# A change to a kernel

A Trainium2 kernel in Tile for eight cores. Each change is traced through the code before it is run; then its result is given, and at the end why.

## The reference

~~~python
import numpy as np
import jax
import jax.numpy as jnp
def _softmax(x, axis=-1):
    return jax.nn.softmax(x, axis=axis)
def _gelu(x):
    return jax.nn.gelu(x, approximate=True)
def _silu(x):
    return jax.nn.silu(x)
def _sigmoid(x):
    return jax.nn.sigmoid(x)
def _layernorm(x, axis=-1, eps=1e-05):
    m = jnp.mean(x, axis=axis, keepdims=True)
    v = jnp.var(x, axis=axis, keepdims=True)
    return (x - m) / jnp.sqrt(v + eps)
def _scatter_add(tgt, idx, src, axis=0):
    return tgt.at[idx].add(src)
def _segment_sum(src, seg, n):
    return jax.ops.segment_sum(src, seg, n)
kernel_name = 'mk_adj_resnorm_d4_adj_r2_22e05a'
def setup_float32(seed: int=0):
    np.random.seed(seed)
    _w = jnp.asarray
    def _rec_inputs():
        import jax
        import jax.numpy as jnp
        _gk = jax.random.key(0)
        x = -0.0005207 + 1.001 * jax.random.normal(jax.random.fold_in(_gk, 1), (4096, 128), jnp.float32)
        _w = (1.0 + jnp.arange(4096, dtype=jnp.float32)) ** (-0.5)
        _w = _w / _w.mean()
        _pij = jnp.clip(0.000976562 * _w[:, None] * _w[None, :], 0.0, 1.0)
        _a = jax.random.uniform(jax.random.fold_in(_gk, 2), (4096, 4096)) < _pij
        _a = jnp.logical_or(_a, jnp.eye(4096, dtype=bool))
        _af = _a.astype(jnp.float32)
        _af = _af * jax.random.uniform(jax.random.fold_in(_gk, 3), (4096, 4096), jnp.float32, 0.05, 1)
        adj = _af
        return (x, adj)
    x, adj = _rec_inputs()
    def _L0_gnn_setup():
        import jax, jax.numpy as jnp
        import numpy as np
        key = jax.random.key(0)
        k1, k2, k3, k4 = jax.random.split(key, 4)
        n, in_dim, out_dim = (8192, 128, 128)
        h = jax.random.normal(k1, (n, in_dim), dtype=jnp.float32)
        adj = jax.random.uniform(k2, (n, n), dtype=jnp.float32)
        W_self = jax.random.normal(k3, (in_dim, out_dim), dtype=jnp.float32) * (1.0 / np.sqrt(in_dim))
        W_neigh = jax.random.normal(k4, (in_dim, out_dim), dtype=jnp.float32) * (1.0 / np.sqrt(in_dim))
        return {'h': h, 'adj': adj, 'W_self': W_self, 'W_neigh': W_neigh}
    _L0_gnn_all = _L0_gnn_setup()
    _L0_gnn_in = {k: v for k, v in _L0_gnn_all.items() if k in ('W_self', 'W_neigh')}
    del _L0_gnn_all
    def _L1_gnn_setup():
        import jax, jax.numpy as jnp
        import numpy as np
        N = 8192
        F_IN = 128
        F_OUT = 128
        key = jax.random.key(0)
        k1, k2, k3, k4 = jax.random.split(key, 4)
        features = jax.random.normal(k1, (N, F_IN), dtype=jnp.float32)
        adj = jax.random.uniform(k2, (N, N), dtype=jnp.float32)
        kernel = jax.random.normal(k3, (F_IN, F_OUT), dtype=jnp.float32) * 0.02
        bias = jax.random.normal(k4, (F_OUT,), dtype=jnp.float32) * 0.02
        return {'features': features, 'adj': adj, 'kernel': kernel, 'bias': bias}
    _L1_gnn_all = _L1_gnn_setup()
    _L1_gnn_in = {k: v for k, v in _L1_gnn_all.items() if k in ('kernel', 'bias')}
    del _L1_gnn_all
    def _L2_gnn_setup():
        import jax, jax.numpy as jnp
        import numpy as np
        N = 4096
        D = 128
        key = jax.random.key(0)
        kx, ka, kw1, kw2 = jax.random.split(key, 4)
        x = jax.random.normal(kx, (N, D), dtype=jnp.float32)
        A = jax.random.uniform(ka, (N, N), dtype=jnp.float32)
        s = 0.05
        W1 = jax.random.normal(kw1, (D, D), dtype=jnp.float32) * s
        b1 = jnp.zeros((D,), dtype=jnp.float32)
        W2 = jax.random.normal(kw2, (D, D), dtype=jnp.float32) * s
        b2 = jnp.zeros((D,), dtype=jnp.float32)
        return {'x': x, 'A': A, 'W1': W1, 'b1': b1, 'W2': W2, 'b2': b2}
    _L2_gnn_all = _L2_gnn_setup()
    _L2_gnn_in = {k: v for k, v in _L2_gnn_all.items() if k in ('W1', 'b1', 'W2', 'b2')}
    del _L2_gnn_all
    def _L3_gnn_setup():
        import jax, jax.numpy as jnp
        import numpy as np
        N = 8192
        U = 128
        AVG_DEGREE = 32
        key = jax.random.key(0)
        kx, ka, kw = jax.random.split(key, 3)
        x = jax.random.normal(kx, (N, U), dtype=jnp.float32)
        adj = (jax.random.uniform(ka, (N, N)) < AVG_DEGREE / N).astype(jnp.float32)
        W = jax.random.normal(kw, (U, U), dtype=jnp.float32) * 0.05
        b = jnp.zeros((U,), dtype=jnp.float32)
        return {'x': x, 'adj': adj, 'W': W, 'b': b}
    _L3_gnn_all = _L3_gnn_setup()
    _L3_gnn_in = {k: v for k, v in _L3_gnn_all.items() if k in ('W', 'b')}
    del _L3_gnn_all
    return {'x': x, 'adj': adj, 'L0_gnn_W_self': _L0_gnn_in['W_self'], 'L0_gnn_W_neigh': _L0_gnn_in['W_neigh'], 'L1_gnn_kernel': _L1_gnn_in['kernel'], 'L1_gnn_bias': _L1_gnn_in['bias'], 'L2_gnn_W1': _L2_gnn_in['W1'], 'L2_gnn_b1': _L2_gnn_in['b1'], 'L2_gnn_W2': _L2_gnn_in['W2'], 'L2_gnn_b2': _L2_gnn_in['b2'], 'L3_gnn_W': _L3_gnn_in['W'], 'L3_gnn_b': _L3_gnn_in['b']}
def reference_float32(x, adj, L0_gnn_W_self, L0_gnn_W_neigh, L1_gnn_kernel, L1_gnn_bias, L2_gnn_W1, L2_gnn_b1, L2_gnn_W2, L2_gnn_b2, L3_gnn_W, L3_gnn_b):
    import jax
    import jax.numpy as jnp
    def _L0_gnn_ref(h, adj, W_self, W_neigh):
        import jax, jax.numpy as jnp
        import numpy as np
        deg = jnp.clip(jnp.sum(adj, axis=1, keepdims=True), 1.0)
        h_neigh = adj @ h / deg
        return h @ W_self + h_neigh @ W_neigh
    def _L1_gnn_ref(features, adj, kernel, bias):
        import jax, jax.numpy as jnp
        import numpy as np
        N = 8192
        F_IN = 128
        F_OUT = 128
        xw = features @ kernel
        out = adj @ xw
        return jax.nn.relu(out + bias)
    def _L2_gnn_ref(x, A, W1, b1, W2, b2):
        import jax, jax.numpy as jnp
        import numpy as np
        N = 4096
        D = 128
        h = jax.nn.relu(jnp.matmul(A, jnp.matmul(x, W1)) + b1)
        h = jax.nn.relu(jnp.matmul(A, jnp.matmul(h, W2)) + b2)
        return h
    def _L3_gnn_ref(x, adj, W, b):
        import jax, jax.numpy as jnp
        import numpy as np
        N = 8192
        U = 128
        AVG_DEGREE = 32
        adj = jax.lax.stop_gradient(adj)
        neigh1 = adj @ x
        x1 = jax.nn.swish(neigh1 @ W + b)
        neigh2 = adj @ x1
        x2 = jax.nn.swish(neigh2 @ W + b)
        return x2
    x = _layernorm(x + _L0_gnn_ref(x, adj, L0_gnn_W_self, L0_gnn_W_neigh), axis=-1)
    x = _layernorm(x + _L1_gnn_ref(x, adj, L1_gnn_kernel, L1_gnn_bias), axis=-1)
    x = _layernorm(x + _L2_gnn_ref(x, adj, L2_gnn_W1, L2_gnn_b1, L2_gnn_W2, L2_gnn_b2), axis=-1)
    x = _layernorm(x + _L3_gnn_ref(x, adj, L3_gnn_W, L3_gnn_b), axis=-1)
    return x
_drawn_inputs = setup_float32
def setup_float32(seed=0):
    import zlib
    import numpy as np
    out = dict(_drawn_inputs(seed))
    spreads = {'L2_gnn_b1': (0.0, 0.1), 'L2_gnn_b2': (0.0, 0.1), 'L3_gnn_b': (0.0, 0.1)}
    factors = {}
    for name, (base, spread) in spreads.items():
        noise = np.random.default_rng([zlib.crc32(name.encode()), seed]).standard_normal(out[name].shape)
        drawn = base * np.exp(spread * noise) if base else spread * noise
        out[name] = jnp.asarray(drawn.astype(out[name].dtype))
    for name, factor in factors.items():
        out[name] = (out[name] * factor).astype(out[name].dtype)
    return out
def setup_inputs():
    return {k: jnp.asarray(v).astype(jnp.bfloat16) for k, v in setup_float32(0).items()}
def reference(**inputs):
    out = reference_float32(**{k: v.astype(jnp.float32) for k, v in inputs.items()})
    return jax.tree.map(lambda v: v.astype(jnp.bfloat16), out)
~~~

## The kernel

This version passes the check below.

~~~python
from concourse import mybir
import concourse.bass as bass
from concourse.masks import make_identity
F32 = mybir.dt.float32
BF = mybir.dt.bfloat16
ALU = mybir.AluOpType
ACTF = mybir.ActivationFunctionType
ET = mybir.EngineType
GROUPS = [list(range(8))]
QUARTERS = [(0, 0), (1, 0), (2, 0), (3, 0), (0, 1), (1, 1), (2, 1), (3, 1), (0, 2), (1, 2), (0, 3), (1, 3), (2, 2), (2, 3), (3, 2), (3, 3)]
LOADS = [("A", *e) for e in QUARTERS]
for _before, _load in (((0, 3), ("own",)), ((0, 3), ("W", "L0_gnn_W_self")), ((0, 3), ("W", "L0_gnn_W_neigh")), ((2, 0), ("X", 0)), ((2, 1), ("X", 1)), ((1, 2), ("X", 2)), ((2, 2), ("X", 3))):
    LOADS.insert(LOADS.index(("A", *_before)), _load)
def input_shard_spec():
    return {"adj": (("core_a", "core_b", "hbm"), None)}
def kernel(tc, ins, outs):
    nc = tc.nc
    out = outs[0]
    x, adj = ins["x"], ins["adj"]
    WN = ["L0_gnn_W_neigh", "L1_gnn_kernel", "L2_gnn_W1", "L2_gnn_W2", "L3_gnn_W", "L3_gnn_W"]
    BN = [None, "L1_gnn_bias", "L2_gnn_b1", "L2_gnn_b2", "L3_gnn_b", "L3_gnn_b"]
    with tc.sbuf_pool(name="sb", bufs=1) as pool, tc.psum_pool(name="ps", bufs=1) as pp:
        A = [[pool.tile([128, 1024], BF, name=f"A{t}_{g}") for g in range(4)] for t in range(4)]
        X = pool.tile([128, 8, 2, 256], BF, name="X")
        own = pool.tile([128, 2, 256], BF, name="own")
        W = {n: pool.tile([128, 128], BF, name=n) for n in WN[:5] + ["L0_gnn_W_self"]}
        B = {n: pool.tile([128, 128], BF, name=n) for n in BN[1:5]}
        def load_a(t, g):
            u, v = t // 2, t % 2
            src = adj[u * 256:(u + 1) * 256, g * 1024:(g + 1) * 1024].rearrange("(p v) j -> p v j", v=2)
            nc.sync.dma_start(out=A[t][g][:], in_=src[:, v, :])
        def load_x(g):
            src = x[g * 1024:(g + 1) * 1024, :].rearrange("(r u p v) d -> p r u (v d)", r=2, u=2, p=128)
            nc.sync.dma_start(out=X[:, g * 2:g * 2 + 2, :, :], in_=src)
        def load_w(n):
            nc.sync.dma_start(out=W[n][:], in_=ins[n][:, :])
        def load_b(n):
            nc.sync.dma_start(out=B[n][:], in_=ins[n].rearrange("(o d) -> o d", o=1).broadcast_to([128, 128]))
        with tc.manual_schedule(engines={ET.SP}):
            for e in LOADS:
                if e[0] == "own":
                    rank = nc.sync.partition_id()
                    nc.sync.dma_start(out=own[:], in_=x[bass.ds(rank * 512, 512), :].rearrange("(u p v) d -> p u (v d)", u=2, p=128))
                elif e[0] == "A":
                    load_a(*e[1:])
                elif e[0] == "X":
                    load_x(e[1])
                else:
                    load_w(e[1])
            for q in range(1, 5):
                load_w(WN[q])
                load_b(BN[q])
        idf = pool.tile([128, 128], F32, name="idf")
        warm = pool.tile([128, 512], BF, name="warm")
        idb = pool.tile([128, 128], BF, name="idb")
        eps = pool.tile([128, 1], F32, name="eps")
        expo = pool.tile([128, 1], F32, name="expo")
        dummy = pool.tile([128, 2], F32, name="dummy")
        with tc.manual_schedule(engines={ET.DVE, ET.Activation}):
            nc.vector.memset(warm[:], 0.0)
            nc.vector.memset(eps[:], 1e-5)
            nc.vector.memset(expo[:], -0.5)
            nc.scalar.activation(out=dummy[:, 0:1], in_=eps[:], func=ACTF.Sqrt)
            make_identity(nc, idf[:])
            nc.vector.tensor_copy(idb[:], idf[:])
        AT = pool.tile([128, 16, 512], F32, name="AT")
        ATb = AT[:].bitcast(BF).rearrange("p g (i two) -> p g two i", two=2)
        H = [[pool.tile([128, 8, 128], BF, name=f"H{q}_{t}") for t in range(4)] for q in range(5)]
        HO = [pool.tile([128, 8, 2, 128], BF, name=f"HO{u}") for u in range(2)]
        junk = pool.tile([128, 1024], BF, name="junk")
        junk2 = pool.tile([128, 1024], BF, name="junk2")
        degp = pool.tile([128, 4, 4], F32, name="degp")
        deg = pool.tile([128, 4], F32, name="deg")
        z2 = pool.tile([128, 4, 128], F32, name="z2")
        xT = pool.tile([128, 4, 128], BF, name="xT")
        tp = [pp.tile([128, 512], F32, name=f"tp{i}") for i in range(3)]
        yps = [pp.tile([128, 512], F32, name=f"y{i}") for i in range(4)]
        misc = pp.tile([128, 512], F32, name="misc")
        resid = [None] * 4
        clock = [0]
        events = []
        def at(delay, fn):
            events.append((clock[0] + delay, len(events), fn))
        fired = set()
        def advance(n):
            clock[0] += n
            while True:
                due = sorted(e for e in ((d, i) for d, i, _ in events) if e[0] <= clock[0] and e[1] not in fired)
                if not due:
                    return
                fired.add(due[0][1])
                events[due[0][1]][2]()
        shared = [t[:] for row in H for t in row] + [t[:] for t in HO]
        with tc.collective(replica_groups=GROUPS, shared_outs=shared, sems=8) as cc:
            def send(q, t, src):
                dst, buf = (H[q][t][:], H[q][t]) if q < 5 else (HO[t // 2][:, :, t % 2, :], HO[t // 2])
                sem = cc.sems[q % 2 * 4 + t]
                inc = cc.remote_dma_broadcast_einops(dst, src[:], remote_sem=sem, repeat="R p f -> S p R f")
                cc.wait_inc(sem, inc, acquire=[dst])
            def mm(q, t, r, b, start, stop):
                u, v = t // 2, t % 2
                lhs = X[:, r, u, v * 128:(v + 1) * 128] if q == 0 else H[q - 1][t][:, r, :]
                nc.tensor.matmul(yps[b][:, 0:128], lhs, ATb[:, r * 2 + u, v, b * 128:(b + 1) * 128], start=start, stop=stop)
                advance(1)
            def finish(q, t):
                yt = pool.tile([128, 128], BF, name=f"yt{q}_{t}")
                nc.scalar.copy(yt[:], yps[t][:, 0:128])
                z = yps[t][:, 128:256] if q == 0 else (tp + [misc])[t][:, 0:128]
                o = pool.tile([128, 128], BF, name=f"o{q}_{t}")
                s = pool.tile([128, 128], F32, name=f"s{q}_{t}")
                mv = pool.tile([128, 2], F32, name=f"mv{q}_{t}")
                sd = pool.tile([128, 1], F32, name=f"sd{q}_{t}")
                bias_on_pe = (q, t) in ((1, 0), (5, 2), (5, 3))
                bias_on_dve = q > 0 and not bias_on_pe
                pool_rstd = q == 5 or q == 0 and t < 2
                st = pool.tile([128, 6], F32, name=f"st{q}_{t}")
                zb = pool.tile([128, 128], F32, name=f"zb{q}_{t}")
                zz = zb[:] if bias_on_dve else z
                def project():
                    if bias_on_pe:
                        nc.tensor.matmul(z, idb[:], B[BN[q]][:], start=True, stop=False)
                        clock[0] += 1
                    nc.tensor.matmul(z, yt[:], W[WN[q]][:], start=not bias_on_pe, stop=True)
                    clock[0] += 1
                def bias():
                    nc.vector.tensor_tensor(out=zb[:], in0=z, in1=B[BN[q]][:], op=ALU.add)
                def act():
                    if q == 2:
                        nc.vector.tensor_scalar(out=o[:], in0=zz, scalar1=0.0, scalar2=None, op0=ALU.max)
                    elif q == 4:
                        nc.scalar.activation(out=o[:], in_=zz, func=ACTF.Silu)
                    elif q == 5:
                        nc.scalar.activation(out=zb[:], in_=zz, func=ACTF.Silu)
                def add():
                    if q == 0:
                        nc.vector.scalar_tensor_tensor(out=s[:], in0=zz, scalar=deg[:, t:t + 1], in1=z2[:, t, :], op0=ALU.mult, op1=ALU.add)
                    elif q == 5:
                        nc.vector.tensor_tensor(out=s[:], in0=zb[:], in1=resid[t][:], op=ALU.add)
                    else:
                        nc.vector.scalar_tensor_tensor(out=s[:], in0=zz, scalar=0.0, in1=resid[t][:], op0=ALU.max, op1=ALU.add)
                def stats():
                    nc.vector.bn_stats(st[:], s[:])
                def aggr():
                    nc.vector.bn_aggr(mv[:], st[:])
                def rstd1():
                    if pool_rstd:
                        nc.vector.tensor_scalar(out=mv[:, 1:2], in0=mv[:, 1:2], scalar1=1e-5, scalar2=None, op0=ALU.add)
                        nc.gpsimd.tensor_tensor(out=sd[:], in0=mv[:, 1:2], in1=expo[:], op=ALU.pow)
                    else:
                        nc.scalar.activation(out=sd[:], in_=mv[:, 1:2], func=ACTF.Sqrt, bias=eps[:])
                def rstd2():
                    nc.vector.reciprocal(out=sd[:], in_=sd[:])
                def norm():
                    nc.vector.tensor_scalar(out=o[:], in0=s[:], scalar1=mv[:, 0:1], scalar2=sd[:], op0=ALU.subtract, op1=ALU.mult)
                    resid[t] = o
                    if q == 5 and t == 3:
                        nc.vector.tensor_copy(HO[0][:, 4, 0, 0:1], HO[0][:, 4, 0, 0:1])
                wait = 4 if (q, t) == (0, 2) else 0
                steps = [(8 + wait, project)]
                c = 11 + (8 if (q, t) == (0, 1) else wait)
                if bias_on_dve:
                    steps.append((c, bias))
                    c += 5
                if q in (2, 4, 5):
                    steps.append((c, act))
                    c += 4
                if q not in (2, 4):
                    steps += [(c, add), (c + 5, stats), (c + 10, aggr), (c + 13, rstd1)]
                    c += 18
                    if not pool_rstd:
                        steps.append((c, rstd2))
                        c += 3
                    else:
                        c += 9 if q == 5 else 10
                    steps.append((c, norm))
                    c += 6
                if (q, t) == (0, 2):
                    steps[1:] = [(15, add), (20, stats), (31, aggr), (32, rstd1), (42, rstd2), (45, norm)]
                    c = 50
                if q in (1, 3):
                    k = 5 if bias_on_dve else 0
                    steps[1:] = [(14 + k, add), (19 + k, stats), (24 + k, aggr), (27 + k, rstd1), (32 + k, rstd2), (36 + k, norm)]
                    if bias_on_dve:
                        steps.append((14, bias))
                    c = 41 + k
                steps.append((c, lambda: send(q, t, o)))
                for d, fn in steps:
                    at(d, fn)
            with tc.manual_schedule(engines={ET.PE, ET.Activation, ET.DVE, ET.Pool}):
                for k in range(6):
                    nc.tensor.matmul(misc[:], warm[:, 0:128], warm[:], start=True, stop=True)
                made = [0]
                def transp(t, g):
                    pt = tp[made[0] % 3]
                    made[0] += 1
                    Af = A[t][g][:].bitcast(F32)
                    for i in range(4):
                        nc.tensor.transpose(pt[:, i * 128:(i + 1) * 128], Af[:, i * 128:(i + 1) * 128], idf[:])
                        advance(2)
                    nc.scalar.copy(AT[:, g * 4:(g + 1) * 4, t * 128:(t + 1) * 128], pt[:].rearrange("p (k i) -> p k i", k=4))
                def row_sums(t, g):
                    nc.vector.tensor_scalar(out=junk[:], in0=A[t][g][:], scalar1=1.0, scalar2=None,
                                            op0=ALU.mult, op1=ALU.add, accum_out=degp[:, t, g:g + 1])
                def row_sums_act(t, g):
                    nc.scalar.activation(out=junk2[:], in_=A[t][g][:], func=ACTF.Copy, accum_out=degp[:, t, g:g + 1])
                def degree(t, start, step):
                    d = deg[:, t:t + 1]
                    at(start, lambda: nc.vector.reduce_sum(out=d, in_=degp[:, t, :], axis=mybir.AxisListType.X))
                    at(start + step, lambda: nc.vector.tensor_scalar(out=d, in0=d, scalar1=1.0, scalar2=None, op0=ALU.max))
                    at(start + 2 * step, lambda: nc.vector.reciprocal(out=d, in_=d))
                def mm0(t, g):
                    for i in range(4):
                        ru = g * 4 + i
                        for v in range(2):
                            mm(0, (ru % 2) * 2 + v, ru // 2, t, start=(ru == 0 and v == 0), stop=(ru == 15 and v == 1))
                    if g == 3:
                        finish(0, t)
                xTp = misc[:].bitcast(BF)[:, 0:512]
                def own_t(*_):
                    for k in range(4):
                        u, v = k // 2, k % 2
                        nc.tensor.transpose(xTp[:, k * 128:(k + 1) * 128], own[:, u, v * 128:(v + 1) * 128], idb[:])
                    nc.scalar.copy(xT[:].rearrange("p k i -> p (k i)"), xTp)
                def own_z(*_):
                    for k in range(4):
                        nc.tensor.matmul(misc[:, k * 128:(k + 1) * 128], xT[:, k, :], W["L0_gnn_W_self"][:], start=True, stop=True)
                    nc.vector.tensor_tensor(out=z2[:].rearrange("p k d -> p (k d)"), in0=misc[:], in1=own[:].rearrange("p u f -> p (u f)"), op=ALU.add)
                emit = {"T": transp, "M": mm0, "S": row_sums, "R": row_sums_act, "X": own_t, "Z": own_z}
                degrees = {"D0": (0, 0, 0), "D1": (1, 0, 4), "D2": (2, 1, 4), "D3": (3, 1, 8)}
                plan = ("T0 T1 S0 M0 T2 S1 M1 T3 S2 M2 T4 S3 M3 T5 S4 M4 T6 S5 M5 T7 S6 M6 T8 S7 M7 T9 S8 M8 X S9 T10 M9 S10 D0 Z T11 S11 M10 D1 "
                        "T12 M11 T13 M12 R12 S13 T14 S14 D2 T15 M13 S15 D3 M14 M15")
                for step in plan.split():
                    if step in degrees:
                        degree(*degrees[step])
                        advance(0)
                    else:
                        emit[step[0]](*(QUARTERS[int(step[1:])] if len(step) > 1 else ()))
                for q in range(1, 6):
                    if q == 4:
                        at(44, lambda: nc.scalar.activation(out=dummy[:, 1:2], in_=eps[:], func=ACTF.Silu))
                    order = [(0, 0), (0, 1), (0, 2), (0, 3), (1, 0)]
                    if q == 1:
                        order += [(1, 1), (1, 2), (2, 0), (2, 1, 0, 4), (3, 0), (2, 1, 4, 8), (3, 1), (2, 2), (3, 2)]
                    elif q in (2, 4):
                        order += [(1, 1), (1, 2), (2, 0), (2, 1), (3, 0), (3, 1), (2, 2), (3, 2)]
                    else:
                        order += [(2, 0), (3, 0), (1, 1), (2, 1), (3, 1), (1, 2), (2, 2), (3, 2)]
                    order += [(1, 3), (2, 3), (3, 3)]
                    for k, b, *part in order:
                        for r in range(*(part or (8,))):
                            mm(q, k, r, b, start=(k == 0 and r == 0), stop=(k == 3 and r == 7))
                        if k == 3:
                            finish(q, b)
                while len(fired) < len(events):
                    advance(4)
        dst = out.rearrange("(r u p v) d -> p r u (v d)", r=8, u=2, p=128)
        for u, r0, r1 in ((0, 0, 4), (0, 4, 8), (1, 0, 8)):
            nc.sync.dma_start(out=dst[:, r0:r1, u, :], in_=HO[u][:, r0:r1, :, :].rearrange("p r v d -> p r (v d)"))
~~~

## The check

Each version is built for the chip and then run in the instruction-level simulator with its race detector on. The run must end, and the outputs must be finite and agree with the reference within bounds. A version can fail by a data race, a semaphore race, a deadlock, NaN or inf, wrong values, a read of memory that it has not written, or a refusal by the build. The simulator fills memory that was never written with NaN and refuses most reads of bytes that still belong to an earlier tile. Tile gives a tile its slot at its first write; tiles of one tag take their slots in the order in which the code first writes them, while other ready work may be reordered; a deadlock over slots is found when the kernel is built. The race detector takes semaphore waits and drains, with what follows from them, as order. Queue order serves between TensorE's matmuls and transposes, except in the row-tile case below; on another engine it does not order a compute instruction's write after an earlier compute instruction's read, whatever the distance. It also counts as data races, when nothing orders them, two engines on one PSUM bank and 32-partition quadrant, reads included; two matmuls from different row tiles of one tiling mode into one bank and quadrant; and two Pool instructions in which different Q7 cores both read or both write the same 16 partitions, the cores being counted from each operand's start partition. A wait on an engine's compute instruction covers its earlier compute instructions. Most reads of SBUF or PSUM bytes last written under another tensor's name are refused, padding included.

## Change 1, to the kernel above

~~~diff
--- before.py
+++ after.py
@@ -69,7 +69,7 @@
         HO = [pool.tile([128, 8, 2, 128], BF, name=f"HO{u}") for u in range(2)]
         junk = pool.tile([128, 1024], BF, name="junk")
         junk2 = pool.tile([128, 1024], BF, name="junk2")
-        degp = pool.tile([128, 4, 4], F32, name="degp")
+        degp = pool.tile([128, 4, 5], F32, name="degp")
         deg = pool.tile([128, 4], F32, name="deg")
         z2 = pool.tile([128, 4, 128], F32, name="z2")
         xT = pool.tile([128, 4, 128], BF, name="xT")
@@ -156,7 +156,7 @@
                     if q == 5 and t == 3:
                         nc.vector.tensor_copy(HO[0][:, 4, 0, 0:1], HO[0][:, 4, 0, 0:1])
                 wait = 4 if (q, t) == (0, 2) else 0
-                steps = [(8 + wait, project)]
+                steps = [(7 if (q, t) == (1, 0) else 8 + wait, project)]
                 c = 11 + (8 if (q, t) == (0, 1) else wait)
                 if bias_on_dve:
                     steps.append((c, bias))
@@ -179,7 +179,9 @@
                     c = 50
                 if q in (1, 3):
                     k = 5 if bias_on_dve else 0
-                    steps[1:] = [(14 + k, add), (19 + k, stats), (24 + k, aggr), (27 + k, rstd1), (32 + k, rstd2), (36 + k, norm)]
+                    if (q, t) == (1, 1):
+                        k += 1
+                    steps[1:] = [(14 + k, add), (19 + k, stats), (24 + k, aggr), (27 + k, rstd1), (32 + k, rstd2), (36 + k if t else 33, norm)]
                     if bias_on_dve:
                         steps.append((14, bias))
                     c = 41 + k
@@ -198,14 +200,18 @@
                         nc.tensor.transpose(pt[:, i * 128:(i + 1) * 128], Af[:, i * 128:(i + 1) * 128], idf[:])
                         advance(2)
                     nc.scalar.copy(AT[:, g * 4:(g + 1) * 4, t * 128:(t + 1) * 128], pt[:].rearrange("p (k i) -> p k i", k=4))
-                def row_sums(t, g):
-                    nc.vector.tensor_scalar(out=junk[:], in0=A[t][g][:], scalar1=1.0, scalar2=None,
+                def row_sums(t, g, lo=0):
+                    nc.vector.tensor_scalar(out=junk[:, lo:], in0=A[t][g][:, lo:], scalar1=1.0, scalar2=None,
                                             op0=ALU.mult, op1=ALU.add, accum_out=degp[:, t, g:g + 1])
-                def row_sums_act(t, g):
-                    nc.scalar.activation(out=junk2[:], in_=A[t][g][:], func=ACTF.Copy, accum_out=degp[:, t, g:g + 1])
+                def row_sums_act(t, g, hi=1024):
+                    col = g if hi == 1024 else 4
+                    nc.scalar.activation(out=junk2[:, 0:hi], in_=A[t][g][:, 0:hi], func=ACTF.Copy, accum_out=degp[:, t, col:col + 1])
+                def row_sums_both(t, g):
+                    row_sums(t, g, 512)
+                    row_sums_act(t, g, 512)
                 def degree(t, start, step):
                     d = deg[:, t:t + 1]
-                    at(start, lambda: nc.vector.reduce_sum(out=d, in_=degp[:, t, :], axis=mybir.AxisListType.X))
+                    at(start, lambda: nc.vector.reduce_sum(out=d, in_=degp[:, t, 0:5 if t == 3 else 4], axis=mybir.AxisListType.X))
                     at(start + step, lambda: nc.vector.tensor_scalar(out=d, in0=d, scalar1=1.0, scalar2=None, op0=ALU.max))
                     at(start + 2 * step, lambda: nc.vector.reciprocal(out=d, in_=d))
                 def mm0(t, g):
@@ -225,10 +231,10 @@
                     for k in range(4):
                         nc.tensor.matmul(misc[:, k * 128:(k + 1) * 128], xT[:, k, :], W["L0_gnn_W_self"][:], start=True, stop=True)
                     nc.vector.tensor_tensor(out=z2[:].rearrange("p k d -> p (k d)"), in0=misc[:], in1=own[:].rearrange("p u f -> p (u f)"), op=ALU.add)
-                emit = {"T": transp, "M": mm0, "S": row_sums, "R": row_sums_act, "X": own_t, "Z": own_z}
+                emit = {"T": transp, "M": mm0, "S": row_sums, "R": row_sums_act, "B": row_sums_both, "X": own_t, "Z": own_z}
                 degrees = {"D0": (0, 0, 0), "D1": (1, 0, 4), "D2": (2, 1, 4), "D3": (3, 1, 8)}
                 plan = ("T0 T1 S0 M0 T2 S1 M1 T3 S2 M2 T4 S3 M3 T5 S4 M4 T6 S5 M5 T7 S6 M6 T8 S7 M7 T9 S8 M8 X S9 T10 M9 S10 D0 Z T11 S11 M10 D1 "
-                        "T12 M11 T13 M12 R12 S13 T14 S14 D2 T15 M13 S15 D3 M14 M15")
+                        "T12 M11 T13 M12 R12 S13 T14 S14 D2 T15 M13 B15 D3 M14 M15")
                 for step in plan.split():
                     if step in degrees:
                         degree(*degrees[step])
~~~

### Trace

1. Hunks in order.
 - `degp` grows from [128,4,4] to [128,4,5] F32: 64 to 80 bytes a partition.
 - `steps = [(7 if (q, t) == (1, 0) else 8 + wait, project)]`: the projection of (1,0) is issued one tick earlier. It touches `tp[0]`, `yt1_0`, `idb`, one bias tile and one weight tile.
 - In the `q in (1, 3)` list, `k` gains 1 for (1,1), and the norm delay becomes `36 + k if t else 33`. It touches `s`, `mv`, `sd`, `o` of those passes.
 - `row_sums` takes `lo`, `row_sums_act` takes `hi` and column 4, and `row_sums_both` is new. They touch `junk`, `junk2`, `degp`.
 - `reduce_sum` reads 5 columns for t=3 and 4 columns otherwise.
 - `emit` gains "B", and the plan has `B15` in place of `S15`.

2. Does every column of `degp` that is read have a writer? `QUARTERS[15]` is (3,3). `B15` calls `row_sums(3, 3, 512)`, which writes `degp[:, 3, 3:4]` from columns 512..1023, then `row_sums_act(3, 3, 512)`. There `hi` is 512, so `col` is 4 and `degp[:, 3, 4:5]` receives columns 0..511. Columns 0, 1 and 2 of t=3 come from (3,0), (3,1), (3,2): indices 3, 7 and 14, that is S3, S7, S14. The halves cover 0..1023 once. For t=2, index 12 is R12 with `hi` at 1024, so `col` is 2, and S13 writes column 3. Column 4 of t=0..2 has no writer, and `0:5 if t == 3 else 4` never reads it.

3. Order of the degree reads. `D3` follows `B15` in the plan, and its `reduce_sum` is put one tick later, so both accumulators are traced first. One is written by ScalarE and read by VectorE; that read-after-write goes through the tile `degp`, on which dependencies are tracked. `manual_schedule` fixes the order of issue, and nothing printed turns the tracking off. The two `accum_out` columns are disjoint words. `junk` is only written by VectorE and `junk2` only by ScalarE. A[3][3] is merely read by both.

4. Legality of the halves. `A[t][g][:, 512:]` starts 1024 bytes into the row, a multiple of the 2-byte element. `out` and `in0` both hold 512 elements, and the ScalarE pair are both `0:512`. Everything is in SBUF and `accum_out` is F32 [128,1], as in the full-width forms. The growth is 16 bytes, so no space sum is needed.

5. Projection of (1,0) at tick 7. In pass q=1 the order runs (3,0), then `(2, 1, 4, 8)` with 4 matmuls, then (3,1) with 8. `finish(1, 0)` is called after (3,0), so tick 7 falls within the accumulation of `yps[1]`. The projection writes `tp[0][:, 0:128]`, another bank, since each PSUM tile is [128,512] F32, one full 2 KiB bank. Its `start=True` bias matmul thus clears no bits of `yps[1]`; the Trainium skill's PSUM page limits that clear to the output's own bank. The second matmul reads `yt`, written by `nc.scalar.copy` in `finish`, traced before. Nothing in PE order waits on something later.

6. The list for (1,1): `bias_on_dve` is true, so k is 5 and then 6. Bias at 14, add 20, stats 25, aggr 30, rstd1 33, rstd2 38, norm 42, send 47. The sequence is intact.

7. The list for t=0 is next: does 33 stay after `rstd2` in both passes? The expression parses as `(36 + k) if t else 33`, so 33 ignores k.
 - (1,0): it is in the `bias_on_pe` tuple, so `bias_on_dve` is false and k=0. Project 7, add 14, stats 19, aggr 24, rstd1 27, rstd2 32, norm 33, send 41. Norm follows rstd2 by one tick; sound.
 - (3,0): the tuple is `((1, 0), (5, 2), (5, 3))`, without (3,0). So `bias_on_dve` is true and k=5. Project 8, bias 14, add 19, stats 24, aggr 29, rstd1 32, norm 33, rstd2 37, send 46.
 Norm for (3,0) comes before its reciprocal.

8. Could the event loop restore the order? `advance` sorts due events by `(d, i)`, with d the absolute tick and i the index of registration, and fires the smallest first. For (3,0), norm has d = clock+33 and rstd2 d = clock+37, both from one `finish` call with the same clock. Even when several become due together, 33 goes first. rstd1 at 32 fires before both. Registration order does not matter, as the ticks differ.

9. What norm then computes. `pool_rstd` is false for q=3, so rstd1 is `nc.scalar.activation(out=sd[:], in_=mv[:, 1:2], func=ACTF.Sqrt, bias=eps[:])`, giving sd = sqrt(var+eps). Norm uses `op1=ALU.mult` with `sd[:]`. It therefore yields (s−mean)·sqrt(var+eps) where (s−mean)/sqrt(var+eps) is wanted. The reciprocal that follows rewrites `sd3_0`, which nobody reads afterwards. Since Tile derives dependencies from traced order, norm waits for the Sqrt and the reciprocal waits for norm's read: orderly, so no race, and no unwritten byte, as `sd` holds the Sqrt output.

10. Size of the error. The ratio of wrong to right is var+eps per row. s is `resid` (variance about 1) plus relu of the two-layer L2 output. The adjacency rows are unnormalised sums; w_i is (1+i)^−0.5 over its mean, so the first rows have degrees of order a hundred and large L2 outputs. There var is well above 1, and rows next to such hubs are lifted too. The factor is not a shared constant.
 `resid[0] = o` and `send(3, 0, o)` broadcast these rows to all eight cores as H[3][0]. Pass 4 multiplies them by the adjacency for every output row, so tiles t=1..3 are spoiled as well, through Silu, which does not cancel a scale. In pass 5, `resid[0]` against `silu(...)` has the wrong weight, so the last norm does not remove the error. Everything stays finite: squares of moderate values, and sqrt of a positive number.

11. Remaining places: the t≠0 cases of q=3. (3,1), (3,2), (3,3) have k=5: rstd2 37, norm 41, correct. (1,2) and (1,3) are likewise 37 and 41. Send at c=46 follows norm in every case. Semaphore use, `cc.sems[q % 2 * 4 + t]`, is unchanged in number and in order per slot.

12. Weighing. The row-sum split, the extra column and the earlier projection all close. The norm of (3,0) issued four ticks before its reciprocal is certain on every schedule, on every core, for a quarter of the rows, and it spreads through the broadcast. No race, hang, build refusal or unwritten read is seen to come earlier. The forecast is finite but wrong output.

Verdict before the run: it gives wrong values (chance of passing: 3 in 100).

### Result

The version gave wrong values.

~~~text
AssertionError: relative error 4.121359e-01 > 2e-2
assert 0.4121359178201257 < 0.02
~~~

## Trying a fix

Step 7 already found this fault: in the (3,0) pass `norm` is put at 33, while `rstd2`, at 32 + k with k = 5, comes at 37. The norm multiplies by the square root instead of its reciprocal, which fits the message's relative error of 0.412 against the bound of 0.02.

~~~diff
--- before.py
+++ after.py
@@ -182,5 +182,5 @@
                     if (q, t) == (1, 1):
                         k += 1
-                    steps[1:] = [(14 + k, add), (19 + k, stats), (24 + k, aggr), (27 + k, rstd1), (32 + k, rstd2), (36 + k if t else 33, norm)]
+                    steps[1:] = [(14 + k, add), (19 + k, stats), (24 + k, aggr), (27 + k, rstd1), (32 + k, rstd2), (36 + k if t else 33 + k, norm)]
                     if bias_on_dve:
                         steps.append((14, bias))
~~~

With `33 + k`, (1,0) keeps its norm at 33 and (3,0) gets 38, one tick after its reciprocal at 37 and before the send at 46. All other tiles keep their delays. No tile, count or byte is added. The row-sum halves cover all 1024 columns once, and column 4 is read only for t = 3. What remains is a second fault that the wrong values hid, which seems unlikely. Chance of passing: 95 in 100.

The patched version passed the check.

The run confirms that `33 + k` cures the fault: the norm of (3,0) now comes after its reciprocal, and the outputs keep within the bound; the patched version was not run on a chip. Nothing of the change is given up, since (1,0) keeps its norm at 33 and (3,0) norms at 38, earlier than the 41 before the change. The row-sum split and the earlier projection passed only together with the rest, so neither is proven alone.

## Why change 1 failed

The rule comes from the code: ticks decide the order of issue, and dependencies follow that order, so a norm traced before its reciprocal is a well-ordered read of the wrong value and the detector has nothing to report. Before the change `36 + k` carried the same offset as `32 + k`, which kept every norm of passes 1 and 3 four ticks behind its reciprocal.

A chip would be harmed too (not run): it would execute the same instructions in that order, and the formula itself is wrong.

The trace in hindsight. Step 7 decided it, by working out the conditional for both t=0 cases; steps 8 and 9 carried that to sqrt in place of its reciprocal. The recount agrees with the delays given there and in step 6. The size of the error in step 10 rested on an estimate of row degrees and variances, and the result settles that it exceeds the bound. The patched version alters only the norm delay of (3,0) and passes, so the row-sum split, the fifth column of `degp` and the earlier projection hold together in this check. No second fault showed.

To carry over. When a schedule of delays gets a conditional entry, work out how the expression parses and compute every delay for each case that uses it; here the offset `k` fell out of one arm, and only (3,0), the t=0 tile with k=5, had its norm placed before the reciprocal.
